# A change to a kernel

A Trainium2 kernel in raw Bass. Each change is traced through the code before it is run; then its result is given, and at the end why.

## The inputs

From the reference program:

~~~python
kernel_name = 'mk_gps_d1_gnn_r8_59c911'
~~~

The reference program's inputs, by name, type and shape:

~~~text
x: float32 [1250, 768]
src: int32 [21250]
dst: int32 [21250]
L0_gnn_norm_g: float32 [768]
L0_gnn_norm_b: float32 [768]
L0_gnn_W1: float32 [768, 768]
L0_gnn_a_src1: float32 [4, 192]
L0_gnn_a_dst1: float32 [4, 192]
L0_gnn_b1: float32 [768]
L0_gnn_W2: float32 [768, 192]
L0_gnn_a_src2: float32 [2, 96]
L0_gnn_a_dst2: float32 [2, 96]
L0_gnn_b2: float32 [192]
L0_gnn_Wu: float32 [960, 768]
L0_gnn_bu: float32 [768]
L0_mix_kqv_w: float32 [2304, 768]
L0_mix_kqv_b: float32 [2304]
L0_mix_proj_w: float32 [768, 768]
L0_mix_proj_b: float32 [768]
L0_mix_w: float32 [12, 32, 64]
L0_ffn_router_w: float32 [8, 768]
L0_ffn_w1: float32 [8, 256, 768]
L0_ffn_w2: float32 [8, 768, 256]
~~~

## The kernel

This version passes the check below. Parts that the changes do not touch are left out, as marked.

~~~python
import math
from contextlib import ExitStack
import concourse.bass as bass
from concourse import mybir
P = 128
def gps_layer(nc, x, src, dst, norm_g, norm_b, W1, a_src1, a_dst1, b1, W2, a_src2, a_dst2, b2, Wu, bu,
              kqvT, kq_b, v_b, projT, proj_b, mix_w, routerT, w1T, w2T, out):
    F32, F32R, BF16 = mybir.dt.float32, mybir.dt.float32r, mybir.dt.bfloat16
    I32, U32, U16, U8 = mybir.dt.int32, mybir.dt.uint32, mybir.dt.uint16, mybir.dt.uint8
    ALU, ACT, AX = mybir.AluOpType, mybir.ActivationFunctionType, mybir.AxisListType
    N, D = x.shape
    NT = -(-N // P)
    T = NT * P
    LAST = N - (NT - 1) * P
    KD = D // P
    HALF = D // 2
# ... lines 17 to 19 left out
    E, _, FI = w1T.shape
# ... lines 21 to 41 left out
    with ctx:
# ... lines 43 to 46 left out
        before = sb("before", [P, BW])
# ... lines 48 to 54 left out
        accb = sb("accb", [P, D])
        row_t = sb("row_t", [P, D])
        row_b = sb("row_b", [P, D])
# ... lines 58 to 63 left out
        KD_ = sb("KD", [P, 3, P])
# ... lines 65 to 82 left out
        def at(name, off, shape, dt=F32):
            return nc.alloc_sbuf_tensor_at(name, shape, dt, offset=BASE + off)
# ... lines 85 to 98 left out
        xrow = at("xrow", 61440, [P, NT, D])
# ... lines 100 to 105 left out
        M_hi, M_lo = at("M_hi", 73728, [P, 3, D], F32R), at("M_lo", 82944, [P, 3, D], F32R)
# ... lines 107 to 114 left out
        whole = [at(f"whole{i}", SL[i], [P, KD, D]) for i in range(3)]
# ... lines 116 to 140 left out
        DE = D + EM
# ... lines 142 to 152 left out
        x1 = at("x1", 61440, [P, NT, D])
        o2T = [[at(f"o2T{i}{j}", 7680 + 1024 * (2 * i + j), [C2, 2, P], F32R) for j in range(2)] for i in range(2)]
        junk_y = at("junk_y", 105472, [P, D], BF16)
        yrow = [at(f"yrow{i}", 108544 + 3072 * i, [P, D]) for i in range(4)]
        f1_all, f2_all = at("f1_all", 132512, [P, E, KD, FI]), at("f2_all", 12288, [P, E, 2, D])
        NP_ = (2 * N + E * (P - 1)) // P
# ... lines 159 to 166 left out
        mark_a, mark_m = at("mark_a", 0, [P, NM, NP_], BF16), at("mark_m", 1536, [P, NM, 2, NP_], BF16)
        mark_g = at("mark_g", 4608, [P, 2 * NT, 3, NP_], BF16)
# ... lines 169 to 181 left out
        beyond, list_f, gates, owner_f = (small(n, [P, NP_]) for n in ("beyond", "list_f", "gates", "owner_f"))
        fetch, send = small("fetch", [P, NP_], U32), at("send", 97280, [P, 2, NP_], U32)
        owner = small("owner", [P, NP_], I32)
        dm, dv, du = (small(n, [P, E]) for n in ("dm", "dv", "du"))
# ... lines 186 to 195 stand in the diff
        table = [dram(f"table{i}", (TAB + UNUSED, 1), U16) for i in range(2)]
        table_rows = [t[0:TAB, :].rearrange("(s d) o -> s (d o)", d=T) for t in table]
        key_d = dram("key_d", (GR, P))
        acc_d = dram("acc_d", (T, D))
        s_d, m_d = dram("s_d", (2 * H1 * NT, P)), dram("m_d", (H1 * 2 * NT, P))
        v_d, b1w2_d = dram("v_d", (D, D)), dram("b1w2_d", (1, WX))
        y_d = dram("y_d", (T, D))
        def row_of(d, k):
            return d.rearrange("(k t) p -> k (t p)", t=NT)[k:k + 1, :].broadcast_to([P, T])
        def sem(name):
            return ctx.enter_context(nc.semaphore(name))
# ... lines 207 to 213 left out
        hi_done = sem("hi_done")
        blank_done, consts_done, bias_done = sem("blank_done"), sem("consts_done"), sem("bias_done")
        dve_step, act_step = sem("dve_step"), sem("act_step")
# ... lines 217 to 224 stand in the diff
        xn_done, rs2_done = sem("xn_done"), sem("rs2_done")
        accb_done, q_part = sem("accb_done"), sem("q_part")
        kv_blank = sem("kv_blank")
        qn_ready, qn_hi_done, qn_done, m_hi_done = (sem(n) for n in ("qn_ready", "qn_hi_done", "qn_done", "m_hi_done"))
        wa_hi_done, wa_done, wag_done = (sem(n) for n in ("wa_hi_done", "wa_done", "wag_done"))
# ... lines 230 to 237 stand in the diff
        a_in = [sem(f"a_in{i}") for i in range(H1)]
        cnt_in = [sem(f"cnt_in{i}") for i in range(NT)]
        cnt_done, max_done = sem("cnt_done"), sem("max_done")
# ... lines 241 to 246 left out
        y_done, tables_done = sem("y_done"), sem("tables_done")
        y_out = [sem(f"y_out{i}") for i in range(4)]
        f_in = sem("f_in")
# ... lines 250 to 259 stand in the diff
        groups, order = {}, []
        def reserve(*name):
            groups[name] = (len(order) % 8, len(order) // 8)
            order.append(name)
# ... lines 264 to 290 left out
        def after_q(j):
# ... lines 292 to 295 left out
            if j in (10, 14):
                return [("D", g, (j - 10) // 4) for g in range(3)]
# ... lines 298 to 307 left out
        for hf in range(2):
            for t in range(NT):
                reserve("u", hf, t)
                if (hf, t) == (0, 1):
                    for g in range(3):
                        reserve("D", g, 2)
# ... lines 314 to 363 left out
        reserve("yT", 0, 0), reserve("yT", 0, 1)
        for a in range(NP_ + 1):
            if a < NP_:
                reserve("F", a)
            if a + 1 < NP_:
                reserve("yT", a + 1, 0), reserve("yT", a + 1, 1)
# ... lines 370 to 375 left out
            if a < NP_:
# ... lines 377 to 387 left out
        def finished(eng, *name):
            b, used = groups[name]
            eng.wait_ge(bank_full[b], used + 1)
            return bank[b]
# ... lines 392 to 403 left out
        def free(*name):
            return bank_free[groups[name][0]]
# ... lines 406 to 409 left out
        kT, qT, vT = (kqvT[:, i * D:(i + 1) * D] for i in range(3))
        LOADS = [(2, kT, 0, None), (1, kT, 1, None), (0, W1, None, None), (2, vT, None, ("b1w2",)),
                 (0, projT, None, ("wT", KD - 1, 1)), (1, qT, 0, ("k", 1, 2, KD - 1)), (2, qT, 1, ("kvt",)),
                 (0, Wu[0:D, :], 0, ("M", 2, 1)), (1, Wu[0:D, :], 1, ("q", 2, KD - 1)),
# ... lines 414 to 423 left out
        def _(sp):
# ... lines 425 to 467 left out
            sp.dma_start(row_b[:, :], v_b.broadcast_to([P, D])).then_inc(rows_in, 16)
            sp.dma_start(rw_raw[:, :, 0:E], routerT.rearrange("(k p) e -> p k e", p=P)).then_inc(router_in, 16)
            for c in range(5, NCH):
# ... lines 471 to 484 left out
                if c == 21:
# ... lines 486 to 490 left out
                    sp.dma_start(accb[:, :], bu.broadcast_to([P, D])).then_inc(rows_in, 16)
                    sp.dma_start(row_t[:, :], proj_b.broadcast_to([P, D])).then_inc(rows_in, 16)
# ... lines 493 to 520 left out
            sp.dma_start(wuo_raw[:, :, 0:D], Wu[D:, :].rearrange("(k p) n -> p k n", p=C2)).then_inc(g_in, 16)
# ... lines 522 to 527 left out
            def load_expert(w_all, w, e):
                sp.dma_start(w_all[:, e, :, :], w[e].rearrange("(k p) n -> p k n", p=P)).then_inc(f_in, 16)
# ... lines 530 to 536 left out
            for t in range(NT):
                evacuated(sp, "fin", t, 0), evacuated(sp, "fin", t, 1)
                sp.dma_start(out[t * P:t * P + rows(t), :], x1[0:rows(t), t, :]).then_inc(out_sent, 16)
            sp.wait_ge(out_sent, 16 * NT)
            for i in range(2):
                sp.wait_ge(added_out[i], 16 * NP_)
        @block.gpsimd
        def _(pool):
            nc.gpsimd.memset(zero[:, :], 0).then_inc(zero_done, 1)
            nc.gpsimd.memset(first[:, :], OFFSET).then_inc(zero_done, 1)
# ... lines 547 to 568 left out
            pool.wait_ge(zero_done, 2)
# ... lines 570 to 621 left out
            nc.gpsimd.tensor_tensor(wuo_lo[:, :, :], wuo_raw[:, :, :], wuo_hi[:, :, :].bitcast(F32), ALU.subtract).then_inc(g_split, 1)
# ... lines 623 to 634 left out
            for t in range(NT):
                pool.wait_ge(rs3_done, 1 if t in ROOTS[0] else 2)
                if t >= 4:
                    pool.wait_ge(y_out[t % 4], 16 * (t // 4))
# ... lines 639 to 641 left out
            for i in range(4):
                pool.wait_ge(y_out[i], 16 * len(range(i, NT, 4)))
# ... lines 644 to 649 left out
            def send_rows(a, hf):
                if a == 0:
                    pool.wait_ge(send_done, 1)
                    pool.wait_ge(out_sent, 16 * NT)
# ... lines 654 to 672 left out
        def split_half_hi(act, i):
            loaded(act, i)
            k = SLOT[i]
            nc.scalar.activation(w_hi[k][:, :, :], w_raw[k][:, :, :], ACT.Copy).then_inc(w_hi_done, 1)
        def split_half_lo(dve, i):
            k = SLOT[i]
            dve.wait_ge(w_hi_done, SPLITS.index(i) + 1)
            nc.vector.tensor_tensor(w_lo[k][:, :, :], w_raw[k][:, :, :], w_hi[k][:, :, :].bitcast(F32),
                                    ALU.subtract).then_inc(w_split, 1)
# ... lines 682 to 696 left out
        def transposed(b, hf):
            return b[:, 0:3 * P].rearrange("p (k t) -> p k t", k=3)
        @block.scalar
        def _(act):
# ... lines 701 to 705 left out
            def hi_part(dst_hi, src_ap, *name):
                finished(act, *name)
                nc.scalar.activation(dst_hi, src_ap, ACT.Copy).then_inc(hi_done, 1)
# ... lines 709 to 732 left out
            def w1_turned(k):
                for q in range(2):
                    b = finished(act, "wT", k, q)
                    nc.scalar.activation(w1_t[k % 2][:, 3 * q:3 * q + 3, :], transposed(b, q), ACT.Copy).then_inc(free("wT", k, q), 1)
            def v_rows(k):
# ... lines 738 to 741 left out
                for hf in range(2):
                    pair = finished(act, "V", k, hf)[:, 0:2 * WX].rearrange("p (h n) -> p h n", h=2)
                    cols = wa[:, k, :].rearrange("p (j h) -> p h j", h=H1)[:, 2 * hf:2 * hf + 2, :]
                    nc.scalar.activation(cols, pair[:, :, C1:WX], ACT.Copy).then_inc(wa_full, 1)
# ... lines 746 to 750 left out
            for j, (hf, c, m) in enumerate(K_MAIN):
# ... lines 752 to 754 left out
                if j == 2:
                    root(3, slice(8, NT))
# ... lines 757 to 768 left out
            step(nc.scalar.activation(b1w2[0:1, :], finished(act, "b1w2")[0:1, 0:WX], ACT.Copy))
# ... lines 770 to 773 left out
            for m in range(KD):
                nc.scalar.activation(G[:, m, :], finished(act, "G", m)[:, 0:MH * M], ACT.Copy).then_inc(free("G", m), 1)
            nc.scalar.activation(ks_row[:, :], finished(act, "ks")[:, 0:MH * M], ACT.Copy).then_inc(free("ks"), 1)
            step(nc.scalar.activation(KVbd[:, :, :], ones[:, :].unsqueeze(1).broadcast_to([P, KD, P]), ACT.Copy, scale=0.0))
            def mixing_blocks():
                b = finished(act, "kvt")
                pairs = b[:, 0:MH * M].rearrange("p (k f) -> p k f", k=KD)
                for q in range(2):
                    for a in range(2):
                        r, f = slice(HD * a, HD * (a + 1)), M * a
                        ins = nc.scalar.activation(KVbd[r, q:KD:2, 64 * q + f:64 * q + f + M], pairs[r, q:KD:2, f:f + M], ACT.Copy)
# ... lines 785 to 788 left out
                for a in range(4):
                    r = slice(M * a, M * (a + 1))
                    ins = nc.scalar.activation(KD_[r, :, r], sums[r, :, r], ACT.Copy)
# ... lines 792 to 796 left out
            def d_out(g, c):
                s, w = CHUNKS[c]
                i = 3 * c + g
                b = finished(act, "D", g, c)
# ... lines 801 to 804 left out
                nc.scalar.activation(Dp[i % 2][:, 0:w], b[:, 0:w], ACT.Identity, bias=eps_c[:, 0:1]).then_inc(free("D", g, c), 1)
            def qn_high(g, c):
                s, w = CHUNKS[c]
                act.wait_ge(qn_ready, 3 * c + g + 1)
                nc.scalar.activation(qn_hi[g][:, s:s + w], qpT[:, g, s:s + w], ACT.Copy).then_inc(qn_hi_done, 1)
            for j, (c, m) in enumerate(Q_MAIN):
# ... lines 811 to 819 left out
                if j == 3:
                    split_half_hi(act, Q0 + 1)
                    for g in range(3):
                        for hf in range(2):
# ... lines 824 to 826 left out
                            nc.scalar.activation(M_hi[:, g, hf * HALF:(hf + 1) * HALF], b[:, 0:HALF],
                                                 ACT.Copy).then_inc(m_hi_done, 1)
# ... lines 829 to 841 left out
            def weight_rows(hf):
                s = slice(hf * HALF, (hf + 1) * HALF)
                b = finished(act, "wb", hf)
                act.wait_ge(accb_done, 1)
                nc.scalar.activation(row_t[:, s], b[:, 0:HALF], ACT.Copy).then_inc(free("wb", hf), 1)
            def h1_out(hf, t):
                b = finished(act, "h1", hf, t)
                heads = h1[:, t, 2 * hf:2 * hf + 2, 0:SO].rearrange("p h (e c) -> p h e c", e=H2)
                nc.scalar.activation(heads[:, :, :, 0:C2], b[:, 0:HALF].rearrange("p (h e c) -> p h e c", h=2, e=H2),
                                     ACT.Copy, scale=rs2[:, t:t + 1]).then_inc(free("h1", hf, t), 1)
# ... lines 852 to 856 left out
            nc.scalar.activation(wag_hi[:, :, :], wag[:, :, :], ACT.Copy).then_inc(wa_hi_done, 1)
            split_gain_hi(act, A0)
            weight_rows(0)
            for c, (s, w) in enumerate(CHUNKS):
# ... lines 861 to 864 left out
                nc.scalar.activation(sc_row[c][:, 0:w], b[0:NS, 0:w], ACT.Copy).then_inc(free("sc", c), 1)
# ... lines 866 to 882 left out
            def rows_out(stage, k, h, row):
                for c, (s, w) in enumerate(CHUNKS):
                    b = finished(act, stage, *k, h, c)
                    nc.scalar.activation(row[:, s:s + w], b[:, 0:w], ACT.Copy).then_inc(free(stage, *k, h, c), 1)
# ... lines 887 to 908 left out
            for k in range(2):
                for m in range(2):
                    b = finished(act, "wuT", k, m)
                    nc.scalar.activation(wuoT[:, k, 3 * m:3 * m + 3, :], b[:, 0:3 * C2].rearrange("p (m c) -> p m c", m=3),
                                         ACT.Copy).then_inc(free("wuT", k, m), 1)
            nc.scalar.activation(lr[:, NT, :], finished(act, "rsum")[:, 0:EM], ACT.Copy).then_inc(free("rsum"), 1)
# ... lines 915 to 917 left out
            step(nc.scalar.activation(wuo_raw[:, :, D:DE], b[0:C2, 0:2 * EM].rearrange("p (k e) -> p k e", k=2), ACT.Copy))
            nc.scalar.sem_inc(free("wuR"), 1)
            nc.scalar.activation(wuo_hi[:, :, :], wuo_raw[:, :, :], ACT.Copy).then_inc(g_hi_done, 1)
            for t in range(NT + 1):
                if t < NT:
                    for h in range(2):
# ... lines 924 to 926 left out
                        nc.scalar.activation(x1T[i % 3][:, :, :], transposed(finished(act, "rT", t, h), h),
                                             ACT.Copy).then_inc(free("rT", t, h), 1)
                if t:
                    nc.scalar.activation(lrow[:, (t - 1) * P:t * P], finished(act, "lrT", t - 1)[0:EM, 0:P],
                                         ACT.Copy).then_inc(free("lrT", t - 1), 1)
# ... lines 932 to 934 left out
            nc.scalar.activation(lr[:, 0:NT, :], finished(act, "lr")[:, 0:NT * EM].rearrange("p (t e) -> p t e", t=NT),
                                 ACT.Copy).then_inc(free("lr"), 1)
# ... lines 937 to 947 left out
            def rows_away(t):
                act.wait_ge(y_done, t + 1)
                nc.scalar.dma_start(y_d[t * P:(t + 1) * P, :], yrow[t % 4][:, :]).then_inc(y_out[t % 4], 16)
            for t in range(NT + 1):
# ... lines 952 to 957 left out
                if t == NT - 1:
                    root(5, slice(0, 6))
            squares(NT - 1)
            root(6, slice(6, NT))
# ... lines 962 to 968 left out
                rows_away(t)
            def turned_rows(a):
                if a >= 2:
# ... lines 972 to 988 stand in the diff
            def step(ins):
                steps[0] += 1
                ins.then_inc(dve_step, 1)
                dve.wait_ge(dve_step, steps[0])
            def lo_part(dst_lo, src_ap, dst_hi, *name):
                dve.wait_ge(hi_done, hi_count[name])
                nc.vector.tensor_tensor(dst_lo, src_ap, dst_hi.bitcast(F32), ALU.subtract).then_inc(free(*name), 1)
            roots = [0]
            def inv_std_begin(mvt, tiles=slice(0, NT)):
                roots[0] += 1
                nc.vector.tensor_scalar(nt1[:, tiles], mvt[:, tiles, 1], EPS, None, ALU.add).then_inc(var_done, 1)
            def inv_std_end(rs, tiles=slice(0, NT)):
# ... lines 1001 to 1006 left out
            def inv_std(mvt, rs, tiles=slice(0, NT)):
# ... lines 1008 to 1011 left out
            def tile_stats(rows_t, t, mvt):
                nc.vector.bn_stats(stats[:, t, 0, :], rows_t[:, t, 0:HALF]).then_inc(dve_step, 1)
                nc.vector.bn_stats(stats[:, t, 1, :], rows_t[:, t, HALF:D]).then_inc(dve_step, 1)
# ... lines 1015 to 1022 left out
            nc.vector.memset(rw_raw[:, :, E:E + 1], -1.0 / D).then_inc(mean_done, 1)
# ... lines 1024 to 1033 left out
            step(nc.vector.tensor_tensor(key_off[:, :].rearrange("p (c k) -> p c k", k=KW),
                                         key[:, :].rearrange("p (c k) -> p c k", k=KW),
                                         trash_c[:, :].unsqueeze(1).broadcast_to([P, GR // KW, KW]), ALU.subtract))
            step(nc.vector.tensor_copy(iota8[:, :], iota8i[:, :]))
            def x_lo(tiles):
                for t in tiles:
                    for h in range(2):
                        s = (slice(None), slice(3 * h, 3 * h + 3), slice(t * P, (t + 1) * P))
                        lo_part(xnT[1][s], transposed(psum("xT", t, h), h), xnT[0][s], "xT", t, h)
            for tiles in SPANS:
# ... lines 1044 to 1046 left out
                inv_std(mv, rs1, slice(tiles[0], tiles[-1] + 1))
                for t in tiles:
                    nc.vector.tensor_scalar(xrow[:, t, :], xrow[:, t, :], mv[:, t, 0:1], rs1[:, t:t + 1],
                                            ALU.subtract, ALU.mult).then_inc(xn_done, 1)
# ... lines 1051 to 1053 left out
            def compare_chunk(c):
# ... lines 1055 to 1064 left out
                s = slice(c * KC, (c + 1) * KC)
# ... lines 1066 to 1104 left out
            for g in range(3):
                for hf in range(2):
                    i, s = 2 * g + hf, slice(hf * HALF, (hf + 1) * HALF)
                    dve.wait_ge(m_hi_done, i + 1)
                    nc.vector.tensor_tensor(M_lo[:, g, s], finished(dve, "M", g, hf)[:, 0:HALF], M_hi[:, g, s].bitcast(F32),
                                            ALU.subtract).then_inc(free("M", g, hf), 1)
            split_half_lo(dve, U0)
            for c, (s, w) in enumerate(CHUNKS):
                for g in range(3):
                    evacuated(dve, "D", g, c)
# ... lines 1115 to 1117 left out
                for g in range(3):
                    dve.wait_ge(qn_hi_done, 3 * c + g + 1)
                    nc.vector.tensor_tensor(qn_lo[:, g, s:s + w], qpT[:, g, s:s + w], qn_hi[g][:, s:s + w].bitcast(F32),
                                            ALU.subtract).then_inc(qn_done, 1)
# ... lines 1122 to 1142 left out
            for hf in range(2):
                for t in range(NT):
# ... lines 1145 to 1147 left out
                    if (hf, t) == (0, 2):
                        dve.wait_ge(wa_hi_done, 1)
                        nc.vector.tensor_tensor(wag_lo[:, :, :], wag[:, :, :], wag_hi[:, :, :].bitcast(F32),
                                                ALU.subtract).then_inc(wag_done, 1)
# ... lines 1152 to 1158 left out
            nc.vector.tensor_copy(ident_b[:, :], ident[:, :]).then_inc(ident_done, 1)
# ... lines 1160 to 1163 left out
            for i in range(NT):
                r = slice(i * P, (i + 1) * P)
                dve.wait_ge(cnt_in[i], 32)
                nc.vector.tensor_tensor(cnt[i][:, r], cnt[i][:, r], ident[:, :], ALU.add).then_inc(cnt_diag, 1)
            maxima = [0]
            def masked_max(pen_t, rows_a, hs, dt):
# ... lines 1170 to 1172 left out
                for h in hs:
                    if rows_a is a_row and dt == 0:
                        dve.wait_ge(a_in[h], 16)
                    ins = nc.vector.tensor_tensor_reduce(
                        out=junk_m[:, :], in0=rows_a[h][:, :], in1=pen_t[:, :], scale=1.0, scalar=-3e38,
                        op0=ALU.subtract, op1=ALU.max, accum_out=mxc[:, h, dt:dt + 1])
                    step(ins) if h != hs[-1] else ins.then_inc(max_done, 1)
            def leaky_max(heads, h, n):
# ... lines 1181 to 1184 left out
                step(nc.vector.tensor_tensor(ucol[:, h:h + n, 0, :], sc, mc, ALU.subtract))
                nc.vector.scalar_tensor_tensor(out=ucol[:, h:h + n, 1, :], in0=sc, scalar=SLOPE, in1=mc, op0=ALU.mult,
                                               op1=ALU.subtract).then_inc(m_done, 1)
# ... lines 1188 to 1265 left out
            def bias_of_layer():
                dve.wait_ge(rows_in, 112)
                step(nc.vector.tensor_tensor(row_t[:, 0:HALF], row_t[:, 0:HALF], row_t[:, HALF:D], ALU.add))
# ... lines 1269 to 1298 left out
            def root_begin(tiles):
                dve.wait_ge(sq_done, tiles[-1] + 1)
                roots[0] += 1
                s = slice(tiles[0], tiles[-1] + 1)
                nc.vector.tensor_scalar(nt1[:, s], mv3[:, s, 1], 1.0 / D, EPS, ALU.mult, ALU.add).then_inc(var_done, 1)
            def root_end(tiles):
                inv_std_end(rs2, slice(tiles[0], tiles[-1] + 1))
# ... lines 1306 to 1323 left out
            nc.vector.tensor_tensor(prob[:, :, :], prob[:, :, :], over_e(r10[:, :]), ALU.subtract).then_inc(logits_done, 1)
# ... lines 1325 to 1328 left out
            tok, iota_t, of_tile = cst[:, 138:139], cst[:, 0:NP_], cst[:, 139:LT0]
# ... lines 1330 to 1358 left out
            chosen_at = slice(0, 2 * NT)
            step(nc.vector.tensor_reduce(out=spot[:, chosen_at], in_=pick[:, :, :, :], op=ALU.add, axis=AX.X))
            def marks(s, n):
                step(nc.vector.tensor_copy(spot_i[:, s], spot[:, s]))
                step(nc.vector.tensor_scalar(spot_b[:, s], spot_i[:, s], P - 1, None, ALU.bitwise_and))
                step(nc.vector.tensor_scalar(spot_a[:, s], spot_i[:, s], 7, None, ALU.logical_shift_right))
                step(nc.vector.tensor_tensor(mark_b[:, s, :], cst_i[:, 0:P].unsqueeze(1).broadcast_to([P, n, P]),
                                             spot_b[:, s].unsqueeze(2).broadcast_to([P, n, P]), ALU.is_equal))
                step(nc.vector.tensor_tensor(mark_a[:, s, :], cst_i[:, 0:NP_].unsqueeze(1).broadcast_to([P, n, NP_]),
# ... lines 1368 to 1373 stand in the diff
            lb = finished(dve, "list")
            step(nc.vector.scalar_tensor_tensor(out=list_f[:, :], in0=lb[:, 0:NP_], scalar=float(P), in1=beyond[:, :], op0=ALU.mult, op1=ALU.add))
            step(nc.vector.tensor_tensor(list_f[:, :], list_f[:, :], lb[:, NP_:2 * NP_], ALU.add))
            nc.vector.tensor_copy(fetch[:, :], list_f[:, :]).then_inc(fetch_done, 1)
            nc.vector.sem_inc(free("list"), 1)
            step(nc.vector.tensor_tensor(ends_at[:, :, :], iota_t.unsqueeze(2).broadcast_to([P, NP_, E]),
# ... lines 1380 to 1385 stand in the diff
            step(nc.vector.tensor_tensor(dv[:, :], diagonal(place), dm[:, :], ALU.is_ge))
            step(nc.vector.tensor_tensor(dv[:, :], dv[:, :], diagonal(chosen), ALU.mult))
            step(nc.vector.tensor_scalar(dv[:, :], dv[:, :], -1.0, 1.0, ALU.mult, ALU.add))
            nc.vector.tensor_copy(outside[:, :], dv[:, :]).then_inc(outside_done, 1)
# ... lines 1390 to 1392 left out
            nc.vector.tensor_scalar(bal[:, :], b[:, 0:E], 1.0, 1.0 - 0.9, ALU.subtract, ALU.mult).then_inc(free("imp"), 1)
# ... lines 1394 to 1404 left out
            for i in range(3):
                step(nc.vector.tensor_copy(g_part[i][:, :], g2[:, :]))
                if i < 2:
                    step(nc.vector.tensor_tensor(g2[:, :], g2[:, :], g_part[i][:, :], ALU.subtract))
# ... lines 1409 to 1414 stand in the diff
            nc.vector.sem_inc(free("rank"), 1)
            step(nc.vector.tensor_scalar(du[:, :], end_of[:, :], float(P), None, ALU.mult))
            step(nc.vector.tensor_tensor(du[:, :], spot[:, dummies], du[:, :], ALU.is_lt))
            step(nc.vector.tensor_tensor(du[:, :], du[:, :], dv[:, :], ALU.mult))
# ... lines 1419 to 1426 left out
            def expert_rows(a):
                if a == 0:
                    db = finished(dve, "dlist")
                    step(nc.vector.scalar_tensor_tensor(out=list_f[:, :], in0=db[:, 0:NP_], scalar=float(P), in1=list_f[:, :],
                                                        op0=ALU.mult, op1=ALU.add))
                    step(nc.vector.tensor_tensor(list_f[:, :], list_f[:, :], db[:, NP_:2 * NP_], ALU.add))
                    step(nc.vector.tensor_scalar(send[:, 0, :], list_f[:, :], 2.0, None, ALU.mult))
                    nc.vector.tensor_scalar(send[:, 1, :], list_f[:, :], 2.0, 1.0, ALU.mult, ALU.add).then_inc(send_done, 1)
                    nc.vector.sem_inc(free("dlist"), 1)
                    gb = finished(dve, "glist")
                    step(nc.vector.tensor_reduce(out=gates[:, :], op=ALU.add, axis=AX.X,
                                                 in_=gb[:, 0:3 * NP_].rearrange("p (i a) -> p a i", i=3)))
                    nc.vector.sem_inc(free("glist"), 1)
                    dve.wait_ge(out_sent, 16 * NT)
                for hf in range(2):
                    if a >= 3:
                        dve.wait_ge(added_out[hf], 16 * (a - 2))
                    b = finished(dve, "S", a, hf)
                    ins = nc.vector.tensor_scalar(orow[a % 3][:, hf * HALF:(hf + 1) * HALF], b[:, 0:HALF], gates[:, a:a + 1], None, ALU.mult)
                    ins.then_inc(orow_done, 1)
                dve.wait_ge(orow_done, 2 * (a + 1))
# ... lines 1448 to 1457 stand in the diff
                return nc.tensor.matmul(o, l, r, start=first, stop=last)
            def mm3(o, lhs, rhs, first, last):
                mm(o, lhs[0], rhs[0], first, False)
                mm(o, lhs[0], rhs[1], False, False)
                return mm(o, lhs[1], rhs[0], False, last)
# ... lines 1463 to 1482 left out
            def k_features(j):
# ... lines 1484 to 1486 left out
                for i in range(CHUNKS[c][1] // P):
                    o = b[:, 64 * i:64 * (i + 1)]
                    mm(o, kq[j % 2][0][:, i * P:(i + 1) * P], wk[:, m, :], True, False)
                    ins = mm(o, kq[j % 2][1][:, i * P:(i + 1) * P], negk[:, :], False, True)
# ... lines 1491 to 1494 left out
            def fold_weights(k):
                evacuated(pe, "wT", k, 0), evacuated(pe, "wT", k, 1)
                for hf in range(2):
                    b = take(pe, "V", k, hf)
                    mm(b[:, 0:2 * WX], w1_t[k % 2][:, 3 * hf + 1, :], w2x[:, hf, 1:3, :].rearrange("p s n -> p (s n)"), True, False)
                    mm(b[:, 0:WX], w1_t[k % 2][:, 3 * hf, :], w2x[:, hf, 0, :], False, False)
                    mm(b[:, WX:2 * WX], w1_t[k % 2][:, 3 * hf + 2, :], w2x[:, hf, 3, :], False, True).then_inc(full("V", k, hf), 1)
            for j, (hf, c, m) in enumerate(K_MAIN):
# ... lines 1503 to 1508 left out
                for k in range(KD):
                    ins = mm3(b[:, 0:w], wt(K0 + hf, k, (m % 3) * P, P), xn(k, s, w), k == 0, k == KD - 1)
# ... lines 1511 to 1529 left out
            for f in range(2):
                for s, (k, r0, r1) in enumerate(SLOT_ROWS):
                    k = 3 * f + k
                    ins = mm(b[:, 0:WX], gb_c[:, 2, k:k + 1].broadcast_to([P, P]), w2x[:, f, s, :], f == 0 and s == 0, f == 1 and s == 3)
            ins.then_inc(full("b1w2"), 1)
            for m in range(KD):
                b = take(pe, "G", m)
                for t in range(NT):
# ... lines 1538 to 1541 left out
                    ins = mm(b[:, 0:MH * M], xrow[0:rows(t), t, m * P:(m + 1) * P], kp[0:rows(t), t, :], t == 0, t == NT - 1)
                ins.then_inc(full("G", m), 1)
            b = take(pe, "ks")
            for t in range(NT):
                ins = mm(b[:, 0:MH * M], ones[0:rows(t), :], kp[0:rows(t), t, :], t == 0, t == NT - 1)
            ins.then_inc(full("ks"), 1)
            def keys_by_values():
# ... lines 1549 to 1552 left out
                for p in range(KD):
                    o = b[:, 2 * M * p:2 * M * (p + 1)]
                    for k in range(KD):
                        mm(o, whole[SLOT[WV]][:, k, p * P:(p + 1) * P], G[:, k, 2 * M * p:2 * M * (p + 1)], k == 0, False)
                    ins = mm(o, row_b[0:1, p * P:(p + 1) * P], ks_row[0:1, 2 * M * p:2 * M * (p + 1)], False, True)
# ... lines 1558 to 1562 left out
            def mix_weights():
                evacuated(pe, "kvt")
                loaded(pe, PR)
                for g in range(3):
                    for hf in range(2):
                        b = take(pe, "M", g, hf)
                        for q in range(2):
                            ins = mm(b[:, 0:HALF], KVbd[:, 2 * g + q, :],
                                     whole[SLOT[PR]][:, 2 * g + q, hf * HALF:(hf + 1) * HALF], q == 0, q == 1)
                        ins.then_inc(full("M", g, hf), 1)
            def norms(c):
                s, w = CHUNKS[c]
                evacuated(pe, "ksT")
                for g in range(3):
                    evacuated(pe, "qf", c, g)
                    b = take(pe, "D", g, c)
                    mm(b[:, 0:w], KD_[:, g, :], qpT[:, g, s:s + w], True, True).then_inc(full("D", g, c), 1)
            def q_features(j):
# ... lines 1581 to 1584 left out
                mm(b[:, 0:w], wq[:, m, :], kq[j % 2][0][:, 0:w], m % 2 == 0, False)
                ins = mm(b[:, 0:w], negq[:, m % 2, :], kq[j % 2][1][:, 0:w], False, m % 2 == 1)
                ins.then_inc(full("qf", c, m // 2) if m % 2 else q_part, 1)
            pe.wait_ge(consts_in, 16 * N_CONST)
            for j, (c, m) in enumerate(Q_MAIN):
# ... lines 1590 to 1592 left out
                for k in range(KD):
                    ins = mm3(b[:, 0:w], wt(Q0 + m // 3, k, (m % 3) * P, P), xn(k, s, w), k == 0, k == KD - 1)
# ... lines 1595 to 1604 left out
            def bias_rows(hf):
                loaded(pe, A0 + hf)
                b = take(pe, "wb", hf)
                for k in range(KD):
                    ins = mm(b[:, 0:HALF], gb_c[:, 1, k:k + 1].broadcast_to([P, P]), w_raw[SLOT[A0 + hf]][:, k, :],
                             k == 0, k == KD - 1)
                ins.then_inc(full("wb", hf), 1)
            def score_rows():
                pe.wait_ge(wag_done, 1)
                for c, (s, w) in enumerate(CHUNKS):
                    b = take(pe, "sc", c)
                    for k in range(KD):
                        ins = mm3(b[0:NS, 0:w], [z[:, k, :] for z in (wag_hi, wag_lo)], xn(k, s, w), k == 0, k == KD - 1)
                    ins.then_inc(full("sc", c), 1)
            def score_columns():
                b = take(pe, "dot")
                for k in range(KD):
                    mm(b[:, NS * NT:NS * (NT + 1)], gb_c[:, 1, k:k + 1].broadcast_to([P, P]), wa[:, k, :], k == 0, k == KD - 1)
# ... lines 1623 to 1628 left out
            def spread_row(stage, k, h, cols):
                for c, (s, w) in enumerate(CHUNKS):
                    b = take(pe, stage, *k, h, c)
                    for t in chunk_tiles(c):
                        ins = mm(b[:, t * P - s:(t + 1) * P - s], cols[:, t:t + 1].broadcast_to([P, P]), ident[:, :], True, True)
# ... lines 1634 to 1638 left out
            def mask_tile(dt):
                if dt == 0:
                    pe.wait_ge(cnt_diag, NT)
                    pe.wait_ge(ident_done, 1)
# ... lines 1643 to 1649 left out
            for hf in range(2):
                split_done(pe, U0 + hf)
                for t in range(NT):
# ... lines 1653 to 1655 left out
                    tok = slice(t * P, (t + 1) * P)
                    b = take(pe, "u", hf, t)
                    for k in range(KD):
                        mm3(b[:, 0:HALF], xn(k, t * P, P), wt(U0 + hf, k, 0, HALF), k == 0, False)
                    for g in range(3):
                        ins = mm3(b[:, 0:HALF], [qn_hi[g][:, tok], qn_lo[:, g, tok]],
# ... lines 1662 to 1675 left out
            for hf in range(2):
                split_done(pe, A0 + hf)
                for t in range(NT):
                    b = take(pe, "h1", hf, t)
                    for k in range(KD):
                        ins = mm3(b[:, 0:HALF], xn(k, t * P, P), wt(A0 + hf, k, 0, HALF), k == 0, k == KD - 1)
# ... lines 1682 to 1716 left out
            for m in range(KD):
                ins = mm(b[:, 0:EM], ones[:, :], rw_raw[:, m, :], m == 0, m == KD - 1)
# ... lines 1719 to 1724 left out
            for k in range(2):
                for m in range(KD):
                    ins = mm(b[0:C2, k * EM:(k + 1) * EM], wuoT[:, k, m, :], rw_raw[:, m, :], m == 0, m == KD - 1)
# ... lines 1728 to 1732 left out
            for t in range(NT + 1):
# ... lines 1734 to 1737 left out
                if t:
                    evacuated(pe, "rT", t - 1, 0), evacuated(pe, "rT", t - 1, 1)
                    b = take(pe, "lrT", t - 1)
                    for m in range(KD):
                        ins = mm(b[0:EM, 0:P], rw_raw[:, m, :], x1T[(2 * (t - 1) + m // 3) % 3][:, m % 3, :], m == 0, m == KD - 1)
# ... lines 1743 to 1754 left out
            for t in range(NT + 1):
                if t < NT:
                    transposes(("o2T", t), lambda j: o2[:, t, j * C2:(j + 1) * C2], 2, C2)
                if t:
                    evacuated(pe, "o2T", t - 1)
                    for hf in range(2):
                        b = take(pe, "fin", t - 1, hf)
                        w = HALF + hf * EM
                        for k in range(2):
                            ins = mm3(b[:, 0:w], [z[:, k, :] for z in o2T[(t - 1) % 2]],
# ... lines 1765 to 1769 left out
            mm(b[:, 0:(NT - 1) * E], tri[:, :], chosen[:, 0:NT - 1, :].rearrange("p t e -> p (t e)"), True, False)
            mm(b[:, (NT - 1) * E:NT * E], tri[0:LAST, :], chosen[0:LAST, NT - 1, :], False, False)
            for d in range(1, NT):
                mm(b[:, d * E:NT * E], ones_b[:, :], chosen[:, 0:NT - d, :].rearrange("p t e -> p (t e)"), False, False)
            for t in range(NT):
                ins = mm(b[:, NT * E:(NT + 1) * E], ones_b[0:rows(t), :], chosen[0:rows(t), t, :], False, t == NT - 1)
# ... lines 1776 to 1778 left out
            for t in range(NT):
                ins = mm(b[:, 0:E], ones[0:rows(t), :], prob[0:rows(t), t, :], t == 0, t == NT - 1)
            ins.then_inc(full("imp"), 1)
            def by_place(name, of, where, width):
                b = take(pe, name)
                for j, i in enumerate(where):
                    r = rows(i % NT) if i < 2 * NT else P
                    ins = mm(b[:, 0:width], mark_b[0:r, i, :], of[0:r, i, :, :].rearrange("p c a -> p (c a)"), j == 0, j == len(where) - 1)
                ins.then_inc(full(name), 1)
            pe.wait_ge(marks_done, 1)
            by_place("list", mark_m, range(2 * NT), 2 * NP_)
            def turn_rows(a):
                pe.wait_ge(got[a % 3], 16 * (a // 3 + 1))
                for h in range(2):
                    transposes(("yT", a, h), lambda j: ygot[a % 3][:, (3 * h + j) * P:(3 * h + j + 1) * P], 3)
            def expert_of(a):
                return pe.value_load(owner[0:1, a:a + 1], min_val=0, max_val=E - 1)
            turn_rows(0)
            pe.wait_ge(owner_done, 1)
            pe.wait_ge(f_in, 16 * 2 * E)
            e_of = {}
            for a in range(NP_ + 1):
# ... lines 1801 to 1809 stand in the diff
                if a == 0:
                    pe.wait_ge(outside_done, 1)
                    b = take(pe, "rank")
                    mm(b[:, 0:E], tri[:, :], outside[:, :], True, True).then_inc(full("rank"), 1)
                if a == 1:
                    pe.wait_ge(marks_done, 2)
                    by_place("dlist", mark_m, range(2 * NT, NM), 2 * NP_)
                    pe.wait_ge(gate_done, 3)
                    by_place("glist", mark_g, range(2 * NT), 3 * NP_)
                if a:
                    evacuated(pe, "hT", a - 1)
                    for hf in range(2):
                        b = take(pe, "S", a - 1, hf)
                        for m in range(2):
                            ins = mm(b[:, 0:HALF], hgT[(a - 1) % 2][:, m, :],
                                     f2_all[:, bass.DynSlice(e_of[a - 1], 1), m, hf * HALF:(hf + 1) * HALF], m == 0, m == 1)
                        ins.then_inc(full("S", a - 1, hf), 1)
                if a < NP_:
                    evacuated(pe, "F", a)
# ... lines 1829 to 1866 left out
~~~

## The check

Each version is built for the chip and then run in the instruction-level simulator with its race detector on. The run must end, and the outputs must be finite and agree with the reference within bounds. A version can fail by a data race, a semaphore race, a deadlock, NaN or inf, wrong values, a read of memory that it has not written, or a refusal by the build. The simulator fills memory that was never written with NaN and refuses most reads of bytes that still belong to an earlier tile.

## Change 1, to the kernel above

~~~diff
--- before.py
+++ after.py
@@ -186,10 +186,13 @@
         outside = small("outside", [P, E], BF16)
         ends_at = at("ends_at", 94848, [P, NP_, E])
         ygot = [at(f"ygot{i}", 120832 + 3072 * i, [P, D]) for i in range(3)]
-        ygT = [at(f"ygT{i}", (181664, 105472)[i], [P, KD, P]) for i in range(2)]
         hrow = [at(f"hrow{i}", (184736, 130048)[i], [P, FI]) for i in range(2)]
         hgT = [at(f"hgT{i}", (131072, 96256)[i], [P, 2, P]) for i in range(2)]
-        orow = [at(f"orow{i}", 61440 + 3072 * i, [P, D]) for i in range(3)]
+        ygT_hi = [at(f"ygT_hi{i}", (181664, 105472)[i], [P, KD, P], F32R) for i in range(2)]
+        ygT_lo = [at(f"ygT_lo{i}", 61440 + 3072 * i, [P, KD, P], F32R) for i in range(2)]
+        orow = [at(f"orow{i}", 67584 + 3072 * i, [P, D]) for i in range(3)]
+        own_hi = [at(f"own_hi{i}", (108544, 76800)[i], [P, KD, FI], F32R) for i in range(2)]
+        own_lo = [at(f"own_lo{i}", (114688, 82944)[i], [P, KD, FI], F32R) for i in range(2)]
         bank = [ctx.enter_context(nc.psum_tensor(f"bank{i}", [P, 512], F32)) for i in range(8)]
         def dram(name, shape, dt=F32):
             return nc.dram_tensor(name, shape, dt).ap()
@@ -217,8 +220,7 @@
         key_done, key_out = sem("key_done"), sem("key_out")
         keyrow_in = [sem(f"keyrow_in{i}") for i in range(KR)]
         match_done, slots_done = sem("match_done"), sem("slots_done")
-        zero_done, wv_free = sem("zero_done"), sem("wv_free")
-        kv_zero = sem("kv_zero")
+        zero_done = sem("zero_done")
         table_zeroed = [sem(f"table_zeroed{i}") for i in range(2)]
         scattered = [sem(f"scattered{i}") for i in range(2)]
         var_done, sqrt_done = sem("var_done"), sem("sqrt_done")
@@ -230,8 +232,7 @@
         w2x_blank, w2x_in, w2x_done = (sem(n) for n in ("w2x_blank", "w2x_in", "w2x_done"))
         wa_full, b1w2_out = sem("wa_full"), sem("b1w2_out")
         v_out = [sem(f"v_out{i}") for i in range(2)]
-        bias2_done = sem("bias2_done")
-        ident_done, cnt_diag, sc_done = sem("ident_done"), sem("cnt_diag"), sem("sc_done")
+        ident_done, cnt_diag = sem("ident_done"), sem("cnt_diag")
         u_in = [sem(f"u_in{i}") for i in range(UR)]
         u_out = [sem(f"u_out{i}") for i in range(UR)]
         dots_done, s_out = sem("dots_done"), sem("s_out")
@@ -250,10 +251,11 @@
         logits_done = sem("logits_done")
         gain_done = sem("gain_done")
         soft_exp, prob_done, chosen_done = sem("soft_exp"), sem("prob_done"), sem("chosen_done")
-        spots_done, mark_b_done, marks_done = sem("spots_done"), sem("mark_b_done"), sem("marks_done")
+        marks_done = sem("marks_done")
         fetch_done, owner_done, outside_done = sem("fetch_done"), sem("owner_done"), sem("outside_done")
-        dummy_done, gate_done, send_done = sem("dummy_done"), sem("gate_done"), sem("send_done")
+        gate_done, send_done = sem("gate_done"), sem("send_done")
         got = [sem(f"got{i}") for i in range(3)]
+        y_hi_done, own_hi_done, own_done = sem("y_hi_done"), sem("own_hi_done"), sem("own_done")
         orow_done = sem("orow_done")
         added_out = [sem(f"added_out{i}") for i in range(2)]
         out_sent = sem("out_sent")
@@ -972,17 +974,32 @@
                     finished(act, "F", a - 2)
                 for h in range(2):
                     b = finished(act, "yT", a, h)
-                    nc.scalar.activation(ygT[a % 2][:, 3 * h:3 * h + 3, :], transposed(b, h), ACT.Copy).then_inc(free("yT", a, h), 1)
+                    nc.scalar.activation(ygT_hi[a % 2][:, 3 * h:3 * h + 3, :], transposed(b, h), ACT.Copy).then_inc(y_hi_done, 1)
+            def own_weights(a):
+                if a >= 2:
+                    finished(act, "F", a - 2)
+                e = act.value_load(owner[0:1, a:a + 1], min_val=0, max_val=E - 1)
+                nc.scalar.activation(own_hi[a % 2][:, :, :].rearrange("p k n -> p (k n)"),
+                                     f1_all[:, bass.DynSlice(e, 1), :, :].rearrange("p o k n -> p (o k n)"), ACT.Copy).then_inc(own_hi_done, 1)
             def silu(a):
                 if a >= 2:
                     finished(act, "hT", a - 2)
                 b = finished(act, "F", a)
                 nc.scalar.activation(hrow[a % 2][:, :], b[:, 0:FI], ACT.Silu).then_inc(free("F", a), 1)
+            act.wait_ge(owner_done, 1)
+            act.wait_ge(f_in, 16 * 2 * E)
+            for i in range(4):
+                act.wait_ge(y_out[i], 16 * len(range(i, NT, 4)))
+            own_weights(0)
             turned_rows(0)
+            act.wait_ge(out_sent, 16 * NT)
+            own_weights(1)
             for a in range(NP_):
                 silu(a)
                 if a + 1 < NP_:
                     turned_rows(a + 1)
+                if a + 2 < NP_:
+                    own_weights(a + 2)
         @block.vector
         def _(dve):
             steps = [0]
@@ -1368,6 +1385,21 @@
                                              spot_a[:, s].unsqueeze(2).broadcast_to([P, n, NP_]), ALU.is_equal))
                 step(nc.vector.tensor_tensor(mark_m[:, s, 0, :], mark_a[:, s, :], of_tile[:, s].unsqueeze(2).broadcast_to([P, n, NP_]), ALU.mult))
                 nc.vector.tensor_scalar(mark_m[:, s, 1, :], mark_a[:, s, :], tok, None, ALU.mult).then_inc(marks_done, 1)
+            def low_rows(a):
+                if a >= 2:
+                    finished(dve, "F", a - 2)
+                for h in range(2):
+                    b = finished(dve, "yT", a, h)
+                    dve.wait_ge(y_hi_done, 2 * a + h + 1)
+                    s = slice(3 * h, 3 * h + 3)
+                    nc.vector.tensor_tensor(ygT_lo[a % 2][:, s, :], transposed(b, h), ygT_hi[a % 2][:, s, :].bitcast(F32),
+                                            ALU.subtract).then_inc(free("yT", a, h), 1)
+            def own_low(a):
+                e = dve.value_load(owner[0:1, a:a + 1], min_val=0, max_val=E - 1)
+                dve.wait_ge(own_hi_done, a + 1)
+                nc.vector.tensor_tensor(own_lo[a % 2][:, :, :].rearrange("p k n -> p (k n)"),
+                                        f1_all[:, bass.DynSlice(e, 1), :, :].rearrange("p o k n -> p (o k n)"),
+                                        own_hi[a % 2][:, :, :].rearrange("p k n -> p (k n)").bitcast(F32), ALU.subtract).then_inc(own_done, 1)
             marks(chosen_at, 2 * NT)
             step(nc.vector.tensor_tensor(end_of[:, :], base_of[:, :], tiles_of[:, :], ALU.add))
             step(nc.vector.tensor_scalar(beyond[:, :], iota_t, end_of[:, E - 1:E], tok, ALU.is_ge, ALU.mult))
@@ -1380,6 +1412,8 @@
                                          end_of[:, :].unsqueeze(1).broadcast_to([P, NP_, E]), ALU.is_ge))
             step(nc.vector.tensor_reduce(out=owner_f[:, :], in_=ends_at[:, :, :], op=ALU.add, axis=AX.X))
             nc.vector.tensor_scalar(owner[:, :], owner_f[:, :], float(E - 1), None, ALU.min).then_inc(owner_done, 1)
+            dve.wait_ge(owner_done, 1)
+            own_low(0)
             def diagonal(v):
                 return v.rearrange("p t e -> p (t e)")[:, 0:E * (E + 1):E + 1]
             step(nc.vector.tensor_scalar(dm[:, :], end_of[:, :], float(P), -float(P), ALU.mult, ALU.add))
@@ -1409,6 +1443,8 @@
                 ins = nc.vector.tensor_tensor(mark_g[:, :, i, :], mark_a[:, chosen_at, :],
                                               g_part[i][:, :].unsqueeze(2).broadcast_to([P, 2 * NT, NP_]), ALU.mult)
                 ins.then_inc(gate_done, 1)
+            low_rows(0)
+            own_low(1)
             rb = finished(dve, "rank")
             dummies = slice(2 * NT, NM)
             step(nc.vector.tensor_tensor(spot[:, dummies], rb[:, 0:E], used_of[:, :], ALU.add))
@@ -1448,10 +1484,14 @@
                 for hf in range(2):
                     nc.vector.sem_inc(free("S", a, hf), 1)
             for a in range(NP_ + 1):
+                if a + 1 < NP_:
+                    low_rows(a + 1)
                 if a:
                     expert_rows(a - 1)
                 if a < NP_:
                     turned_hidden(a)
+                if a + 2 < NP_:
+                    own_low(a + 2)
         @block.tensor
         def _(pe):
             def mm(o, l, r, first, last):
@@ -1801,9 +1841,11 @@
                 if a < NP_:
                     e_of[a] = expert_of(a)
                     evacuated(pe, "yT", a, 0), evacuated(pe, "yT", a, 1)
+                    pe.wait_ge(own_done, a + 1)
                     b = take(pe, "F", a)
                     for k in range(KD):
-                        ins = mm(b[:, 0:FI], ygT[a % 2][:, k, :], f1_all[:, bass.DynSlice(e_of[a], 1), k, :], k == 0, k == KD - 1)
+                        ins = mm3(b[:, 0:FI], [z[a % 2][:, k, :] for z in (ygT_hi, ygT_lo)],
+                                  [z[a % 2][:, k, :] for z in (own_hi, own_lo)], k == 0, k == KD - 1)
                     ins.then_inc(full("F", a), 1)
                 if a + 1 < NP_:
                     turn_rows(a + 1)
~~~

### Trace

1. Hunks in order.
- Hunk 1 replaces `ygT` by `ygT_hi` (same offsets, F32R) and `ygT_lo` at 61440 and 64512, moves `orow` to 67584, and adds `own_hi` and `own_lo`.
- Hunks 2 and 3 drop the semaphore names `wv_free`, `kv_zero`, `bias2_done` and `sc_done`.
- Hunk 4 drops `spots_done`, `mark_b_done` and `dummy_done`, and adds `y_hi_done`, `own_hi_done` and `own_done`.
- Hunk 5 (ScalarE): `turned_rows` increments `y_hi_done` instead of the bank's free semaphore. `own_weights` is new, with waits on `owner_done`, `f_in`, `y_out` and `out_sent`.
- Hunks 6 to 9 (VectorE) define `low_rows` and `own_low`, with calls `own_low(0)`, `low_rows(0)`, `own_low(1)` and calls in the final loop.
- Hunk 10 (TensorE) adds a wait on `own_done` and uses `mm3` for group F.

2. Sizes. `f2_all` starts at 12288 and `x1` at 61440. A row step of 3072 bytes gives D = 768, KD = 6, HALF = 384. `hrow1` at 130048 up to `hgT0` at 131072 gives FI = 256. `f1_all` runs from 132512 to 181664 = 49152 bytes, so E = 8. Each own buffer takes 6·256·4 = 6144 bytes.
- `ygT_lo` covers 61440..67584.
- `orow` covers 67584..76800.
- `own_hi[1]` covers 76800..82944 and `own_lo[1]` covers 82944..89088.
- `own_hi[0]` covers 108544..114688 and `own_lo[0]` covers 114688..120832, where `ygot` begins.

The new buffers do not overlap each other. `x1` with NT = 9 (`root(3, slice(8, NT))` needs at least 9) covers 61440..89088, and `yrow` covers 108544..120832. So `ygT_lo[0]` lies exactly on `x1[:, 0, :]`, `ygT_lo[1]` on tile 1, the own buffers of index 1 on tiles 5 to 8, and those of index 0 on `yrow`.

3. Dropped names: does a printed line still use one? The printed waits use `zero_done`, `marks_done` and `gate_done`, none of the dropped ones. The left-out lines cannot be judged.

4. `own_hi[0]` over `yrow`. The last readers are the DMAs of `rows_away`, which increment `y_out[t % 4]`. ScalarE waits `y_out[i]` for 16·len(range(i, 9, 4)), that is 48, 32, 32, 32, before `own_weights(0)`. The full count means that the data has landed. `own_lo[0]` is written by VectorE after `dve.wait_ge(own_hi_done, a + 1)` = 1, which comes after those waits. `f_in` ordering for the read of `f1_all` on VectorE arrives through the same semaphore. Both are ordered.

5. `own_hi[1]` over `x1` tiles 5 and 6. `act.wait_ge(out_sent, 16 * NT)` = 144 stands directly before `own_weights(1)`, and the DMAs of `out[...]` from `x1` are the `out_sent` producers. `own_low(1)` waits `own_hi_done` 2, so it follows them too. Closed.

6. Is `ygT_lo[0]` over `x1` tile 0 equally guarded? Its writer is VectorE in `low_rows(0)`. For a = 0 it waits for:
- `finished(dve, "yT", 0, h)`, a TensorE transpose behind `got[0]` ≥ 16.
- `y_hi_done` ≥ 1 and then ≥ 2, incremented by `turned_rows(0)` on ScalarE.

On ScalarE the order is the `y_out` waits, `own_weights(0)`, `turned_rows(0)`, and only then `act.wait_ge(out_sent, 16 * NT)`. So `y_hi_done` = 2 carries nothing about `out_sent`. VectorE's own printed wait, `dve.wait_ge(out_sent, 16 * NT)`, is in `expert_rows(0)`, reached at a = 1 of the last loop, much later than `low_rows(0)`.

7. Could another chain carry it? `got[0]` comes from a gather on the Pool queue of `y_d` rows. It needs the `y_out` and fetch results, whose producers are `y_done` and `fetch_done`. The printed Pool wait on `out_sent` sits in `send_rows` at a == 0, which also waits `send_done`. That semaphore is incremented by VectorE in `expert_rows(0)`, so it is later than `low_rows(0)`. The gather's own lines are left out.

`f_in` comes from `load_expert` DMAs on the sync queue, placed before the loop over `t` that sends `out`. Even a shared queue would not help: the Trainium skill's page on DMA says that two DMAs through the same engine are not ordered, and only the completion semaphore is an ordering. The sync engine issues `out[...]` after `evacuated(sp, "fin", t, ...)`, which bounds the start of the read and not its end. No printed chain runs from `out_sent` to `low_rows(0)`.

8. Effect: `sp.dma_start(out[t * P:...], x1[0:rows(t), t, :])` for t = 0 reads 61440..64512 while VectorE may write low parts there. Time usually separates them, since a gather, transposes and the gate arithmetic lie between. No semaphore does, however, and a detector that follows ordering objects whatever the timing. For `low_rows(1)`, at a = 0 of the last loop, `own_low(1)` has already passed `own_hi_done` 2, behind `out_sent`; tile 1 is safe.

9. Reuse in the ring. `own_weights(2)` waits `finished(act, "F", 0)`, and `own_low(2)` waits `own_hi_done` 3, behind it. `low_rows(2)` itself waits F 0. At the end, with NP_ tiles, `own_weights` and `own_low` run to index NP_ - 1, and TensorE waits `own_done` up to NP_. Counts match. `orow` at its new place is first written after `out_sent`.

10. PSUM: ScalarE and VectorE both read a yT bank. VectorE waits `y_hi_done` 2a + h + 1, after ScalarE's read of that bank, while ScalarE's next read is of another bank. The free increment now comes only from VectorE, once per group, so TensorE's next write follows both reads. No collision.

11. Deadlock? VectorE at `own_low(0)` needs ScalarE's `own_hi_done` 1, which needs `owner_done` (already incremented), `f_in` and `y_out`. `low_rows(0)` needs `turn_rows(0)`, whose `fetch_done` was given earlier. `own_low(1)` needs `out_sent`, which depends only on fin. TensorE at a = 0 needs yT 0 freed and `own_done` 1, then does F 0, `turn_rows(1)` and rank; `outside_done` precedes `low_rows(0)`. At a = 1 it needs `low_rows(1)`, after `silu(0)` and `turned_rows(1)`, both ready. `own_low(2)` needs F 0 only. The middle trips keep this shape, and no cycle appears in the printed lines.

12. Legality. `mm3` takes F32R pairs on both sides, like the other split products. Outputs to F32R by Copy and by subtract with a bitcast follow the same form as `split_half_hi` and `split_half_lo`. The flattened patterns of 1536 elements agree on each side. `owner` is read on VectorE after `dve.wait_ge(owner_done, 1)` and on ScalarE after the same wait.

13. Weighing. The one fault is step 6: VectorE's first write of `ygT_lo[0]` against the output DMA's read of `x1` tile 0, with `out_sent` not waited by either engine before it. It would be cured only by an unseen wait. The values would probably be right by timing, so the race should be the first thing reported. The forecast is a data race.

Verdict before the run: it fails with a data race (chance of passing: 14 in 100).

### Result

The version failed with a data race.

~~~text
RaceCondition: Single-core race (core 0)
WRITE(ygT_lo0_226) without proper synchronization with prior op READ(x1_165) that updates out_sent to 16, but this WRITE only waited on out_sent >= 0. The prior op is SDMA packets on HWDGE queue of SP (qSPDynamicHW) engines 0,1,2,3,4,5,6,7,8,9,10,11,12,13,14,15 (#166 on engine 0).
Prior Instruction I-498 :  SP DMACopy wait:S[bank_free5]>=36 out=[dt.float32@out_set:[[768, 128], [1, 768]]] in=[dt.float32@x1_165_set:[[7680, 128], [1, 768]]] queue=qSPDynamicHW mode=Copy oob_is_err=True cce_op=AluOpType.bypass single_packet=False ant_dge_precooked=True  update:S[out_sent]+=16
Current Instruction I-5385 : DVE TensorTensor wait:S[y_hi_done]>=1 out=[dt.float32r@ygT_lo0_226_set:[[768, 128], [1, 384]]] in=[dt.float32@bank3_set:[[512, 128], [1, 384]], dt.float32@ygT_hi0_224_set:[[768, 128], [1, 384]]] op=AluOpType.subtract  update:S[bank_free3]++1
~~~

## Trying a fix

Step 6 found this fault: I-5385 is the first subtract of `low_rows(0)`, covered only by `y_hi_done` ≥ 1, over `x1` tile 0 that I-498 sends under `out_sent`. The pitch 7680 gives NT = 10, so VectorE must wait for 160 before both writes; waiting there leaves `turned_rows(0)` free.

~~~diff
--- before.py
+++ after.py
@@ -1444,4 +1444,5 @@
                                               g_part[i][:, :].unsqueeze(2).broadcast_to([P, 2 * NT, NP_]), ALU.mult)
                 ins.then_inc(gate_done, 1)
+            dve.wait_ge(out_sent, 16 * NT)
             low_rows(0)
             own_low(1)
~~~

Both writes of `low_rows(0)` now follow all ten output reads, and `low_rows(1)` follows in VectorE's order. The wait adds no increment and no memory. VectorE already needed `out_sent` through `own_hi_done` 2 in the next call, so a new deadlock is unlikely. The other new buffers follow `y_out` or `out_sent` already. The remaining risk is a reader hidden in left-out lines, or a later fault that this stop concealed; a pass is the likelier end. Chance of passing: 84 in 100.

The patched version passed the check.

The run confirms that waiting for all ten output DMAs on VectorE removes the race and brings no deadlock in the simulator; the patched version was not run on a chip. The patch cures the fault. It gives up the chance to form the first low parts while the output is still being sent. The later wait on `out_sent` in `expert_rows(0)` is redundant, as it already was in change 1, where `own_low(1)` follows `out_sent` through `own_hi_done` 2. Moving ScalarE's `act.wait_ge(out_sent, 16 * NT)` above `turned_rows(0)` should also order the write, through `y_hi_done`, but it would hold `turned_rows(0)` back; it was not run.

## Why change 1 failed

The deciding rule: a compute engine's write over the source of a DMA must follow the end of the DMA's read, as it does behind a wait, direct or through other semaphores, on the DMA's full completion count (the DMA page of the Trainium skill names the completion semaphore as the ordering that a kernel author has), and here `low_rows(0)` had no such wait before it. `evacuated(sp, "fin", ...)` bounds the start of the read, not its end.

Before the change `orow` held address 61440, and its first write followed the wait on `out_sent` in `expert_rows(0)`.

On a chip nothing orders the pair either, so wrong output rows are possible. The gather and the arithmetic in between make them unlikely in time. Not run.

The trace in hindsight. The forecast was right. Step 6 decided it.

Step 2, "`x1` with NT = 9 ... covers 61440..89088", is false. The message's row step of 7680 over 768 gives NT = 10, so `x1` ends at 92160.

Step 4, "48, 32, 32, 32": for NT = 10 the counts are 48, 48, 32, 32.

Step 5, "= 144": 16·10 = 160.

Step 11, "`own_low(2)` needs F 0 only": on ScalarE `own_weights(2)` also follows `turned_rows(1)`, so yT 1 is needed too. Still no cycle.

Step 7, "two DMAs through the same engine are not ordered", is too broad: within one ring a later packet's write comes after an earlier packet's read. That orders no VectorE write, so the conclusion stands.

Step 7's placing of the `load_expert` calls and its account of the gather rested on left-out lines. Step 11's `fetch_done` order is printed: VectorE gives it before `own_low(0)`; only the gather's wait on it is left out. The result settles that no unseen wait orders the pair.

To carry over. When a new buffer takes the address of a tile that an output DMA still reads, find the wait on that DMA's completion semaphore that precedes the first write, on the writing engine or through the semaphores it waits on. A wait placed on the other engine after the increment that releases the writer gives no order.
